# A change to a kernel

A Trainium2 kernel in raw Bass. Each change is traced through the code before it is run; then its result is given, and at the end why.

## The inputs

The reference program's inputs, by name, type and shape:

~~~text
x: float32 [8, 128, 16, 16]
L0_conv_Wq: float32 [128, 128]
L0_conv_bq: float32 [128]
L0_conv_Wk: float32 [128, 128]
L0_conv_bk: float32 [128]
L0_conv_Wv: float32 [128, 128]
L0_conv_bv: float32 [128]
L1_conv_w_in: float32 [256, 128]
L1_conv_b_in: float32 [256]
L1_conv_dw_w: float32 [224, 1, 7, 7]
L1_conv_dw_b: float32 [224]
L1_conv_pw0_w: float32 [64, 32]
L1_conv_pw0_b: float32 [64]
L1_conv_pw1_w: float32 [128, 64]
L1_conv_pw1_b: float32 [128]
L1_conv_w_out: float32 [128, 128]
L1_conv_b_out: float32 [128]
~~~

## The kernel

This version passes the check below.

~~~python
from contextlib import ExitStack
import concourse.bass as bass
from concourse import mybir
F32 = mybir.dt.float32
ALU = mybir.AluOpType
ACT = mybir.ActivationFunctionType
AX_X = mybir.AxisListType.X
C = 128
B, H, W = 8, 16, 16
HW = H * W
S = 4
GN = 4
K = 7
PAD = K // 2
BW = B * W
CH = 512
NCH = 4
IPC = CH // HW
EPS = 1e-5
OFF_BLOCK = -1e30
POOL_CHUNKS = (0, 1, 3)
POOL_RESIDUAL = (1, 2, 3)
ACT_IMAGES = (3, 5, 7)
WARM = (6, 2, 6, 5, 2, 3, 3, 5)
DIMS = (C // 4, C // 2, C)
T = 2
CPT = C // (T * H)
SIDE = C // T
GCH = T * CPT
RCH = T * GCH
ROUNDS = [(s, n) for s in range(3) for n in range(DIMS[s] // RCH)]
NR = len(ROUNDS)
NG = NR * T
SETS = 8 // T
TAP_ORDER = (3, 0, 1, 2, 4, 5, 6)
ROUNDS_OF = [[r for r, (s, _) in enumerate(ROUNDS) if s == st] for st in range(3)]
PW0_AFTER = 9
PW0_TURNS = NCH // T
H0_AFTER = 7
POOL_BACK = 8
EARLY = [("wq", C), ("wk", C), ("wv", C), ("ident", C), ("offmask", C),
         ("bq", 1), ("bk", 1), ("bv", 1), ("b_inA", 1), ("b_inB", 1), ("pw0_b", 1), ("pw1_b", 1),
         ("b_out", 1), ("eps", 1), ("dw_b", NG)]
LATE = [("w_in", 2 * C), ("pw0", DIMS[1]), ("pw1", C), ("w_out", C)]
def columns(layout):
    at, out = 0, {}
    for name, n in layout:
        out[name] = (at, at + n)
        at += n
    return out, at
E_COL, E_N = columns(EARLY)
L_COL, L_N = columns(LATE)
def in_place(n, j, i, c):
    return n * RCH + j + T * (CPT * i + c)
def out_place(n, i, j, c):
    return n * RCH + i + T * (CPT * j + c)
def build(nc, x, gavg, early, late, taps, out):
    with ExitStack() as ctx:
        def sb(name, shape, dt=F32):
            return ctx.enter_context(nc.sbuf_tensor(name, shape, dt))
        def sem(name):
            return ctx.enter_context(nc.semaphore(name))
        x_sb = sb("x_sb", [C, B, H, W])
        x1 = sb("x1", [C, B, H, W])
        x1n = sb("x1n", [C, B, HW])
        g_sb = sb("g_sb", [C, C])
        e_sb = sb("e_sb", [C, E_N])
        l_sb = sb("l_sb", [C, L_N])
        toep = sb("toep", [C, NR, T, K, SIDE])
        abcA = sb("abcA", [C, H, BW])
        abcB = sb("abcB", [C, H, BW])
        cin = sb("cin", [C, NG, BW])
        cout = sb("cout", [C, NG, BW])
        dw = [sb("dw0", [C, H, BW]), sb("dw1", [C, H, BW]), sb("dw2", [C, H, BW])]
        st = sb("st", [C, B, 6])
        colsum = sb("colsum", [C, B, H, S])
        sums = sb("sums", [C, 2, B, H])
        pairs = sb("pairs", [C, len(POOL_CHUNKS) * IPC, HW // 2])
        dev = sb("dev", [C, B, 2])
        dev2 = sb("dev2", [C, B, 2])
        vpart = sb("vpart", [C, B, 2])
        std = sb("std", [C, B])
        warm = sb("warm", [C, 3])
        a1 = sb("a1", [C, B])
        centred = sb("centred", [C, 2, B, H])
        normed = sb("normed", [C, 2, B, H])
        q_sb = sb("q_sb", [C, C])
        k_sb = sb("k_sb", [C, C])
        v_sb = sb("v_sb", [C, C])
        score = sb("score", [C, C])
        nmax = sb("nmax", [C, 1])
        probs = sb("probs", [C, C])
        rsum = sb("rsum", [C, 1])
        rinv = sb("rinv", [C, 1])
        pnorm = sb("pnorm", [C, C])
        pT = sb("pT", [C, C])
        o_sb = sb("o_sb", [C, B, H])
        mdiff = sb("mdiff", [C, B])
        msum = sb("msum", [C, B])
        m2 = sb("m2", [C, B])
        rcen = sb("rcen", [C, B, H])
        rsq = sb("rsq", [C, B])
        within = sb("within", [C, B])
        vbias = sb("vbias", [C, 1])
        xrow = sb("xrow", [C, B, H])
        yrow = sb("yrow", [C, B, H])
        ysum = sb("ysum", [C, B])
        yd = sb("yd", [C, B, H])
        yd2 = sb("yd2", [C, B, H])
        yq = sb("yq", [C, B])
        v2 = sb("v2", [C, B])
        std2 = sb("std2", [C, B])
        mean2 = sb("mean2", [C, B])
        a2 = sb("a2", [C, B])
        b2 = sb("b2", [C, B])
        bank = [ctx.enter_context(nc.psum_tensor(f"bank{i}", [C, CH], F32)) for i in range(8)]
        psM, psV = bank[6], bank[7]
        psQ, psK, psVt, psS = bank[0], bank[1], bank[2], bank[3]
        psP, psO = bank[4], bank[0]
        unread = bank[5]
        def ecol(name, rows=C):
            a, b = E_COL[name]
            return e_sb[0:rows, a:b]
        def lcol(name, rows=C):
            a, b = L_COL[name]
            return l_sb[0:rows, a:b]
        x_in = [sem(f"x_in{i}") for i in range(NCH)]
        gavg_in, early_in, late_in = sem("gavg_in"), sem("early_in"), sem("late_in")
        taps_in = [sem(f"taps_in{r}") for r in range(NR)]
        pairs_done, colsum_pool = sem("pairs_done"), sem("colsum_pool")
        stats_done, mean_ps, vpart_done, var_ps = sem("stats_done"), sem("mean_ps"), sem("vpart_done"), sem("var_ps")
        std_done, std2_done = sem("std_done"), sem("std2_done")
        normed_done, qk_ps, v_ps, q_done, k_done, v_done = (
            sem("normed_done"), sem("qk_ps"), sem("v_ps"), sem("q_done"), sem("k_done"), sem("v_done"))
        score_ps, score_done, exp_done, pnorm_done = sem("score_ps"), sem("score_done"), sem("exp_done"), sem("pnorm_done")
        pT_ps, pT_done, o_ps = sem("pT_ps"), sem("pT_done"), sem("o_ps")
        ysum_done, mean2_ps, v2_done, var2_ps = sem("ysum_done"), sem("mean2_ps"), sem("v2_done"), sem("var2_ps")
        affine_done, vbias_done = sem("affine_done"), sem("vbias_done")
        x1n_dve, x1n_act = sem("x1n_dve"), sem("x1n_act")
        inA_ps, inB_ps, inA_done, inB_done = sem("inA_ps"), sem("inB_ps"), sem("inA_done"), sem("inB_done")
        cin_in = [sem(f"cin_in{g}") for g in range(NG)]
        conv_ps, conv_act, conv_dve = sem("conv_ps"), sem("conv_act"), sem("conv_dve")
        dw_in = [sem(f"dw_in{r}") for r in range(NR)]
        dw_in_act = sem("dw_in_act")
        h0_done, pw0_ps, h1_done, pw1_ps, h2_done, out_ps = (
            sem("h0_done"), sem("pw0_ps"), sem("h1_done"), sem("pw1_ps"), sem("h2_done"), sem("out_ps"))
        o_done, x1_pool, x1_biased = sem("o_done"), sem("x1_pool"), sem("x1_biased")
        y_done = [sem("y_act"), sem("y_dve")]
        stored = sem("stored")
        dve_step = sem("dve_step")
        x1n_need = []
        for k in range(NCH):
            upto = range((k + 1) * IPC)
            x1n_need.append((len([b for b in upto if b not in ACT_IMAGES]), len([b for b in upto if b in ACT_IMAGES])))
        def pair(t, k):
            return t[:, :, k * IPC * W:(k + 1) * IPC * W]
        def image(t, b):
            return t[:, :, b * W:(b + 1) * W]
        def by_image(t, k):
            return pair(t, k).rearrange("p h (b w) -> p b h w", w=W)
        def last_out(b):
            i, at = ((4 + b // IPC, b % IPC * HW) if b < B // 2 else ((6, 7, 0, 1)[b - B // 2], 0))
            return bank[i][:, at:at + HW].rearrange("p (h w) -> p h w", h=H)
        def pw0_bank(k):
            return bank[4 + k]
        def turn(r):
            return r + PW0_TURNS * (r > PW0_AFTER)
        def conv_bank(r, i):
            return bank[turn(r) % SETS * T + i]
        ACT_BANKS, DVE_BANKS = range(T // 2), range(T // 2, T)
        PER = T // 2
        def source(r, j):
            s, n = ROUNDS[r]
            tile, first = ((abcA, DIMS[0]), (abcA, 2 * DIMS[0]), (abcB, 0))[s]
            at = first + in_place(n, j, 0, 0)
            return tile[at:at + T * (GCH - 1) + 1:T]
        def target(r, i):
            s, n = ROUNDS[r]
            at = out_place(n, i, 0, 0)
            return dw[s][at:at + T * (GCH - 1) + 1:T]
        def wait_evicted(eng, r, i):
            if i in ACT_BANKS:
                eng.wait_ge(conv_act, r * PER + i + 1)
            else:
                eng.wait_ge(conv_dve, r * PER + i - PER + 1)
        def send_back(eng, r, i, done):
            wait_evicted(eng, r, i)
            eng.dma_start(target(r, i), cout[:, r * T + i, :]).then_inc(done, 16)
        def wait_back(eng, s):
            for r in ROUNDS_OF[s]:
                eng.wait_ge(dw_in[r], 16 * (T if r < NR - 1 else PER))
            if s == 2:
                eng.wait_ge(dw_in_act, 16 * PER)
        def conv_bias(r, i):
            at = E_COL["dw_b"][0] + r * T + i
            return e_sb[:, at:at + 1]
        block = ctx.enter_context(nc.Block())
        @block.sync
        def _(sp):
            for k in range(NCH):
                sp.dma_start(x_sb[:, k * IPC:(k + 1) * IPC, :, :].rearrange("c b h w -> c b (h w)"),
                             x[k * IPC:(k + 1) * IPC].rearrange("b c h w -> c b (h w)")).then_inc(x_in[k], 16)
            sp.dma_start(e_sb[:, :], early).then_inc(early_in, 16)
            sp.dma_start(l_sb[:, :], late).then_inc(late_in, 16)
            for r in range(NR):
                sp.dma_start(toep[:, r], taps[:, r]).then_inc(taps_in[r], 16)
            for r in range(NR):
                sp.wait_ge(inA_done if ROUNDS[r][0] < 2 else inB_done, NCH)
                for j in range(T):
                    sp.dma_start(cin[:, r * T + j, :], source(r, j)).then_inc(cin_in[r * T + j], 16)
            for r in range(POOL_BACK, NR - 1):
                for i in range(T):
                    send_back(sp, r, i, dw_in[r])
            for i in ACT_BANKS:
                send_back(sp, NR - 1, i, dw_in[NR - 1])
            for first, end, done, n in [(0, 2, 0, 1), (2, 4, 0, 2), (4, 6, 1, 2), (6, 8, 1, 4)]:
                sp.wait_ge(y_done[done], n)
                sp.dma_start(out[first:end].rearrange("b c h w -> c b (h w)"),
                             x1[:, first:end].rearrange("c b h w -> c b (h w)")).then_inc(stored, 16)
            sp.wait_ge(stored, 16 * 4)
        @block.gpsimd
        def _(pool):
            for n, k in enumerate(POOL_CHUNKS):
                im, half = slice(k * IPC, (k + 1) * IPC), slice(n * IPC, (n + 1) * IPC)
                pool.wait_ge(x_in[k], 16)
                xs = x_sb[:, im].rearrange("p b h w -> p (b h w)").rearrange("p (n s) -> p n s", s=2)
                nc.gpsimd.tensor_tensor(pairs[:, half], xs[:, :, 0], xs[:, :, 1], ALU.add).then_inc(pairs_done, 1)
                pool.wait_ge(pairs_done, n + 1)
                ps = pairs[:, half].rearrange("p b n -> p (b n)").rearrange("p (n s) -> p n s", s=2)
                nc.gpsimd.tensor_tensor(colsum[:, im].rearrange("p b h v -> p (b h v)"), ps[:, :, 0], ps[:, :, 1],
                                        ALU.add).then_inc(colsum_pool, 1)
            pool.wait_ge(o_done, 1)
            for k in POOL_RESIDUAL:
                im = slice(k * IPC, (k + 1) * IPC)
                nc.gpsimd.tensor_tensor(
                    x1[:, im].rearrange("p b h w -> p (b h) w"), x_sb[:, im].rearrange("p b h w -> p (b h) w"),
                    o_sb[:, im].rearrange("p b h -> p (b h)").unsqueeze(2).to_broadcast([C, IPC * H, W]),
                    ALU.add).then_inc(x1_pool, 1)
            pool.wait_ge(early_in, 16)
            pool.wait_ge(x1n_dve, B - len(ACT_IMAGES))
            pool.wait_ge(x1n_act, len(ACT_IMAGES))
            pool.wait_ge(x1_pool, len(POOL_RESIDUAL))
            for k in range(NCH):
                im = slice(k * IPC, (k + 1) * IPC)
                nc.gpsimd.tensor_scalar(x1[:, im], x1[:, im], ecol("b_out"), 1.0, ALU.add, ALU.mult
                                        ).then_inc(x1_biased, 1)
            for r in range(POOL_BACK):
                for i in range(T):
                    send_back(pool, r, i, dw_in[r])
        @block.scalar
        def _(act):
            act.dma_start(g_sb[:, :], gavg).then_inc(gavg_in, 16)
            act.wait_ge(gavg_in, 16)
            nc.scalar.activation(warm[:, 0:1], g_sb[:, 0:1], ACT.Sqrt)
            act.wait_ge(early_in, 16)
            act.wait_ge(var_ps, 1)
            nc.scalar.activation(std[:, :], psV[:, 0:B], ACT.Sqrt, bias=ecol("eps")).then_inc(std_done, 1)
            nc.scalar.activation(warm[:, 1:2], g_sb[:, 0:1], ACT.Exp)
            act.wait_ge(qk_ps, 1)
            nc.scalar.activation(q_sb[:, :], psQ[:, 0:C], ACT.Identity, bias=ecol("bq")).then_inc(q_done, 1)
            act.wait_ge(score_done, 1)
            nc.scalar.activation(probs[:, :], score[:, :], ACT.Exp, bias=nmax[:, :], accum_out=rsum[:, :]
                                 ).then_inc(exp_done, 1)
            act.wait_ge(v_ps, 1)
            nc.scalar.copy(v_sb[:, :], psVt[:, 0:C]).then_inc(v_done, 1)
            nc.scalar.activation(warm[:, 2:3], g_sb[:, 0:1], ACT.Sqrt)
            act.wait_ge(var2_ps, 1)
            nc.scalar.activation(std2[:, :], psV[:, 0:B], ACT.Sqrt, bias=ecol("eps"), scale=8.0 / (GN * HW)
                                 ).then_inc(std2_done, 1)
            act.wait_ge(affine_done, 1)
            for b in ACT_IMAGES:
                if b // IPC in POOL_RESIDUAL:
                    act.wait_ge(x1_pool, POOL_RESIDUAL.index(b // IPC) + 1)
                nc.scalar.activation(x1n[:, b, :], x1[:, b, :, :].rearrange("p h w -> p (h w)"), ACT.Identity,
                                     bias=b2[:, b:b + 1], scale=a2[:, b:b + 1]).then_inc(x1n_act, 1)
            for k in range(NCH):
                act.wait_ge(inA_ps, k + 1)
                nc.scalar.activation(by_image(abcA, k), bank[k][:, :].rearrange("p (b h w) -> p b h w", b=IPC, h=H),
                                     ACT.Identity, bias=ecol("b_inA")).then_inc(inA_done, 1)
            for k in range(NCH):
                act.wait_ge(inB_ps, k + 1)
                nc.scalar.activation(by_image(abcB, k), bank[4 + k][:, :].rearrange("p (b h w) -> p b h w", b=IPC, h=H),
                                     ACT.Identity, bias=ecol("b_inB")).then_inc(inB_done, 1)
            for r in range(NR):
                for i in ACT_BANKS:
                    act.wait_ge(conv_ps, r * T + i + 1)
                    nc.scalar.activation(cout[:, r * T + i, :], conv_bank(r, i)[:, 0:BW], ACT.Identity,
                                         bias=conv_bias(r, i)).then_inc(conv_act, 1)
            for i in DVE_BANKS:
                send_back(act, NR - 1, i, dw_in_act)
            for k in range(NCH // 2):
                act.wait_ge(out_ps, (k + 1) * IPC)
                nc.scalar.copy(x1[:, k * IPC:(k + 1) * IPC].rearrange("p b h w -> p (b h w)"), bank[4 + k][:, :]
                               ).then_inc(y_done[0], 1)
        @block.vector
        def _(dve):
            steps = [0]
            def mark(ins):
                steps[0] += 1
                ins.then_inc(dve_step, 1)
                return steps[0]
            def link(ins):
                dve.wait_ge(dve_step, mark(ins))
            for k in range(NCH):
                dve.wait_ge(x_in[k], 16)
                for b in range(k * IPC, (k + 1) * IPC):
                    nc.vector.bn_stats(st[:, b, :], x_sb[:, b, :, :].rearrange("p h w -> p (h w)")
                                       ).then_inc(stats_done, 1)
            def column_sums(k):
                im = slice(k * IPC, (k + 1) * IPC)
                return nc.vector.tensor_reduce(
                    colsum[:, im], x_sb[:, im].rearrange("p b h (v s) -> p b h v s", s=S), AX_X, ALU.add)
            column_sums(2)
            dve.wait_ge(stats_done, B)
            dve.wait_ge(mean_ps, 1)
            link(nc.vector.tensor_tensor(dev[:, :, :], st[:, :, 1:6:3],
                                         psM[:, 0:B].unsqueeze(2).to_broadcast([C, B, 2]), ALU.subtract))
            link(nc.vector.tensor_tensor(dev2[:, :, :], dev[:, :, :], dev[:, :, :], ALU.mult))
            nc.vector.scalar_tensor_tensor(vpart[:, :, :], st[:, :, 2:6:3], 2.0 / HW, dev2[:, :, :],
                                           ALU.mult, ALU.add).then_inc(vpart_done, 1)
            dve.wait_ge(colsum_pool, len(POOL_CHUNKS))
            link(nc.vector.tensor_reduce(
                sums[:, 0, :, :], colsum[:, :, :, :].rearrange("p b (u s) v -> p (b u) v s", s=S), AX_X, ALU.add))
            def centre(half):
                return nc.vector.scalar_tensor_tensor(
                    centred[:, half, :, :], sums[:, half, :, :], 1.0 / H,
                    psM[:, 0:B].unsqueeze(2).to_broadcast([C, B, H]), ALU.mult, ALU.subtract)
            def normalise(half):
                nc.vector.tensor_tensor(normed[:, half, :, :], centred[:, half, :, :],
                                        a1[:, :].unsqueeze(2).to_broadcast([C, B, H]), ALU.mult
                                        ).then_inc(normed_done, 1)
            link(centre(0))
            dve.wait_ge(std_done, 1)
            link(nc.vector.reciprocal(a1[:, :], std[:, :]))
            normalise(0)
            link(nc.vector.tensor_reduce(sums[:, 1, :, :], colsum[:, :, :, :], AX_X, ALU.add))
            dve.wait_ge(early_in, 16)
            dve.wait_ge(qk_ps, 2)
            nc.vector.tensor_scalar(k_sb[:, :], psK[:, 0:C], ecol("bk"), None, ALU.add).then_inc(k_done, 1)
            link(centre(1))
            dve.wait_ge(score_ps, 1)
            link(nc.vector.scalar_tensor_tensor(score[:, :], psS[:, 0:C], float(C) ** -0.5, ecol("offmask"),
                                                ALU.mult, ALU.add))
            nc.vector.tensor_reduce(nmax[:, :], score[:, :], AX_X, ALU.max, negate=True).then_inc(score_done, 1)
            normalise(1)
            nc.vector.tensor_tensor(mdiff[:, :], st[:, :, 1], st[:, :, 4], ALU.subtract)
            nc.vector.tensor_tensor(msum[:, :], st[:, :, 1], st[:, :, 4], ALU.add)
            nc.vector.tensor_tensor(m2[:, :], st[:, :, 2], st[:, :, 5], ALU.add)
            nc.vector.tensor_scalar(vbias[:, :], ecol("bv"), float(W), None, ALU.mult).then_inc(vbias_done, 1)
            dve.wait_ge(exp_done, 1)
            link(nc.vector.reciprocal(rinv[:, :], rsum[:, :]))
            nc.vector.tensor_scalar(pnorm[:, :], probs[:, :], rinv[:, :], None, ALU.mult).then_inc(pnorm_done, 1)
            link(nc.vector.tensor_tensor(mdiff[:, :], mdiff[:, :], mdiff[:, :], ALU.mult))
            nc.vector.scalar_tensor_tensor(m2[:, :], mdiff[:, :], HW / 4.0, m2[:, :], ALU.mult, ALU.add)
            link(nc.vector.scalar_tensor_tensor(rcen[:, :, :], msum[:, :].unsqueeze(2).to_broadcast([C, B, H]),
                                                -W / 2.0, sums[:, 1, :, :], ALU.mult, ALU.add))
            dve.wait_ge(pT_ps, 1)
            nc.vector.tensor_copy(pT[:, :], psP[:, 0:C]).then_inc(pT_done, 1)
            squared = mark(nc.vector.tensor_tensor(rcen[:, :, :], rcen[:, :, :], rcen[:, :, :], ALU.mult))
            dve.wait_ge(vbias_done, 1)
            xrow_there = mark(nc.vector.tensor_scalar(xrow[:, :, :], sums[:, 1, :, :], 1.0 / W, vbias[:, :],
                                                      ALU.mult, ALU.add))
            dve.wait_ge(dve_step, squared)
            rsq_there = mark(nc.vector.tensor_reduce(rsq[:, :], rcen[:, :, :], AX_X, ALU.add))
            dve.wait_ge(o_ps, 1)
            dve.wait_ge(dve_step, xrow_there)
            yrow_there = mark(nc.vector.scalar_tensor_tensor(
                yrow[:, :, :].rearrange("p b h -> p (b h)"), psO[:, 0:C], float(W),
                xrow[:, :, :].rearrange("p b h -> p (b h)"), ALU.mult, ALU.add))
            dve.wait_ge(dve_step, rsq_there)
            within_there = mark(nc.vector.scalar_tensor_tensor(within[:, :], rsq[:, :], -1.0 / W, m2[:, :],
                                                               ALU.mult, ALU.add))
            dve.wait_ge(dve_step, yrow_there)
            nc.vector.tensor_reduce(ysum[:, :], yrow[:, :, :], AX_X, ALU.add).then_inc(ysum_done, 1)
            nc.vector.tensor_scalar(o_sb[:, :, :].rearrange("p b h -> p (b h)"), psO[:, 0:C], ecol("bv"),
                                    float(W), ALU.add, ALU.mult).then_inc(o_done, 1)
            dve.wait_ge(dve_step, within_there)
            nc.vector.tensor_scalar(within[:, :], within[:, :], 0.0, None, ALU.max)
            dve.wait_ge(o_done, 1)
            def residual(k):
                im = slice(k * IPC, (k + 1) * IPC)
                return nc.vector.tensor_tensor(
                    x1[:, im].rearrange("p b h w -> p (b h) w"), x_sb[:, im].rearrange("p b h w -> p (b h) w"),
                    o_sb[:, im].rearrange("p b h -> p (b h)").unsqueeze(2).to_broadcast([C, IPC * H, W]), ALU.add)
            dve.wait_ge(mean2_ps, 1)
            link(nc.vector.scalar_tensor_tensor(yd[:, :, :], psM[:, 0:B].unsqueeze(2).to_broadcast([C, B, H]),
                                                -8.0 / (GN * H), yrow[:, :, :], ALU.mult, ALU.add))
            link(nc.vector.tensor_tensor(yd2[:, :, :], yd[:, :, :], yd[:, :, :], ALU.mult))
            link(nc.vector.tensor_reduce(yq[:, :], yd2[:, :, :], AX_X, ALU.add))
            nc.vector.scalar_tensor_tensor(v2[:, :], yq[:, :], float(W), within[:, :], ALU.mult, ALU.add
                                           ).then_inc(v2_done, 1)
            nc.vector.tensor_scalar(mean2[:, :], psM[:, 0:B], 8.0 / (GN * H), None, ALU.mult)
            link(residual(0))
            dve.wait_ge(std2_done, 1)
            link(nc.vector.reciprocal(a2[:, :], std2[:, :]))
            for b in range(B):
                if b // IPC in POOL_RESIDUAL:
                    dve.wait_ge(x1_pool, POOL_RESIDUAL.index(b // IPC) + 1)
                if b not in ACT_IMAGES:
                    nc.vector.tensor_scalar(x1n[:, b, :], x1[:, b, :, :].rearrange("p h w -> p (h w)"),
                                            mean2[:, b:b + 1], a2[:, b:b + 1], ALU.subtract, ALU.mult
                                            ).then_inc(x1n_dve, 1)
                if b == 0:
                    nc.vector.scalar_tensor_tensor(b2[:, :], psM[:, 0:B], -8.0 / (GN * H), a2[:, :],
                                                   ALU.mult, ALU.mult).then_inc(affine_done, 1)
            for k in range(NCH):
                dve.wait_ge(inA_ps, k + 1)
            def evict(r):
                for i in DVE_BANKS:
                    dve.wait_ge(conv_ps, r * T + i + 1)
                    nc.vector.tensor_scalar(cout[:, r * T + i, :], conv_bank(r, i)[:, 0:BW], conv_bias(r, i), None,
                                            ALU.add).then_inc(conv_dve, 1)
            for r in range(NR):
                evict(r)
                if r == H0_AFTER:
                    dve.wait_ge(inA_done, NCH)
                    wait_back(dve, 0)
                    for k in range(NCH):
                        at = pair(dw[0][0:DIMS[0]], k)
                        nc.vector.tensor_tensor(at, pair(abcA[0:DIMS[0]], k), at, ALU.mult).then_inc(h0_done, 1)
                if r == PW0_AFTER:
                    wait_back(dve, 1)
                    for k in range(NCH):
                        dve.wait_ge(pw0_ps, k + 1)
                        at = pair(dw[1][0:DIMS[1]], k)
                        nc.vector.scalar_tensor_tensor(
                            at, pw0_bank(k)[0:DIMS[1], :].rearrange("p (h n) -> p h n", h=H), ecol("pw0_b", DIMS[1]),
                            at, ALU.add, ALU.mult).then_inc(h1_done, 1)
            wait_back(dve, 2)
            for b in range(B):
                dve.wait_ge(pw1_ps, b // IPC + 1)
                nc.vector.scalar_tensor_tensor(
                    image(dw[2], b), image(bank[b // IPC][:, :].rearrange("p (h n) -> p h n", h=H), b % IPC),
                    ecol("pw1_b"), image(dw[2], b), ALU.add, ALU.mult).then_inc(h2_done, 1)
            dve.wait_ge(x1_biased, NCH)
            for b in range(B // 2, B):
                dve.wait_ge(out_ps, b + 1)
                nc.vector.tensor_tensor(x1[:, b], x1[:, b], last_out(b), ALU.add).then_inc(y_done[1], 1)
        @block.tensor
        def _(pe):
            mm = nc.tensor.matmul
            gavg = g_sb[:, :]
            def keep_warm(n):
                for _ in range(n):
                    mm(unread[:, 0:C], gavg, gavg, start=True, stop=True)
            pe.wait_ge(gavg_in, 16)
            keep_warm(WARM[0])
            pe.wait_ge(stats_done, B)
            mm(psM[:, 0:B], gavg, st[:, :, 1], start=True, stop=False)
            mm(psM[:, 0:B], gavg, st[:, :, 4], start=False, stop=True).then_inc(mean_ps, 1)
            keep_warm(WARM[1])
            pe.wait_ge(vpart_done, 1)
            mm(psV[:, 0:B], gavg, vpart[:, :, 0], start=True, stop=False)
            mm(psV[:, 0:B], gavg, vpart[:, :, 1], start=False, stop=True).then_inc(var_ps, 1)
            keep_warm(WARM[2])
            pe.wait_ge(early_in, 16)
            pe.wait_ge(normed_done, 1)
            mm(psQ[:, 0:C], ecol("wq"), normed[:, 0, :, :], start=True, stop=True).then_inc(qk_ps, 1)
            mm(psK[:, 0:C], ecol("wk"), normed[:, 0, :, :], start=True, stop=True).then_inc(qk_ps, 1)
            pe.wait_ge(q_done, 1)
            pe.wait_ge(k_done, 1)
            mm(psS[:, 0:C], q_sb[:, :], k_sb[:, :], start=True, stop=True).then_inc(score_ps, 1)
            keep_warm(WARM[3])
            pe.wait_ge(normed_done, 2)
            mm(psVt[:, 0:C], normed[:, 1, :, :], ecol("wv"), start=True, stop=True).then_inc(v_ps, 1)
            keep_warm(WARM[4])
            pe.wait_ge(pnorm_done, 1)
            nc.tensor.transpose(psP[:, 0:C], pnorm[:, :], ecol("ident")).then_inc(pT_ps, 1)
            pe.wait_ge(pT_done, 1)
            pe.wait_ge(v_done, 1)
            mm(psO[:, 0:C], v_sb[:, :], pT[:, :], start=True, stop=True).then_inc(o_ps, 1)
            keep_warm(WARM[5])
            pe.wait_ge(ysum_done, 1)
            mm(psM[:, 0:B], gavg, ysum[:, :], start=True, stop=True).then_inc(mean2_ps, 1)
            keep_warm(WARM[6])
            pe.wait_ge(v2_done, 1)
            mm(psV[:, 0:B], gavg, v2[:, :], start=True, stop=True).then_inc(var2_ps, 1)
            keep_warm(WARM[7])
            pe.wait_ge(late_in, 16)
            for b in range(IPC):
                pe.wait_ge(x1n_dve, b + 1)
                ins = mm(bank[0][:, b * HW:(b + 1) * HW], lcol("w_in")[:, 0:C], x1n[:, b, :], start=True, stop=True)
            ins.then_inc(inA_ps, 1)
            for k in range(1, NCH):
                pe.wait_ge(x1n_dve, x1n_need[k][0])
                pe.wait_ge(x1n_act, x1n_need[k][1])
                mm(bank[k][:, :], lcol("w_in")[:, 0:C], x1n[:, k * IPC:(k + 1) * IPC, :], start=True, stop=True
                   ).then_inc(inA_ps, 1)
            for k in range(NCH):
                mm(bank[4 + k][:, :], lcol("w_in")[:, C:2 * C], x1n[:, k * IPC:(k + 1) * IPC, :],
                   start=True, stop=True).then_inc(inB_ps, 1)
            for r in range(NR):
                pe.wait_ge(taps_in[r], 16)
                for j in range(T):
                    pe.wait_ge(cin_in[r * T + j], 16)
                if r == 0:
                    pe.wait_ge(inA_done, NCH)
                elif r == PW0_TURNS:
                    pe.wait_ge(inB_done, NCH)
                before = turn(r) - SETS
                if before > PW0_AFTER:
                    pe.wait_ge(h1_done, NCH)
                elif before >= 0:
                    freed = before
                    wait_evicted(pe, freed, ACT_BANKS[-1])
                    wait_evicted(pe, freed, DVE_BANKS[-1])
                for kx in TAP_ORDER:
                    lo, hi = max(0, PAD - kx), min(W, W + PAD - kx)
                    for j in range(T):
                        for i in range(T):
                            rows = slice(i * SIDE, (i + 1) * SIDE)
                            src = cin[rows, r * T + j, :].rearrange("p (b w) -> p b w", w=W)[:, :, lo + kx - PAD:hi + kx - PAD]
                            dst = conv_bank(r, i)[j * SIDE:(j + 1) * SIDE, 0:BW].rearrange("p (b w) -> p b w", w=W)[:, :, lo:hi]
                            ins = mm(dst, toep[rows, r, j, kx, :], src, start=(kx == TAP_ORDER[0]),
                                     stop=(kx == TAP_ORDER[-1]))
                            if kx == TAP_ORDER[-1] and j == T - 1:
                                ins.then_inc(conv_ps, 1)
                if r == PW0_AFTER:
                    wait_evicted(pe, r + PW0_TURNS - SETS, ACT_BANKS[-1])
                    wait_evicted(pe, r + PW0_TURNS - SETS, DVE_BANKS[-1])
                    for k in range(NCH):
                        pe.wait_ge(h0_done, k + 1)
                        mm(pw0_bank(k)[0:DIMS[1], :], lcol("pw0", DIMS[0]), pair(dw[0][0:DIMS[0]], k),
                           start=True, stop=True).then_inc(pw0_ps, 1)
            for k in range(NCH):
                if k == 0:
                    wait_evicted(pe, NR - 1 - PW0_TURNS, ACT_BANKS[-1])
                    wait_evicted(pe, NR - 1 - PW0_TURNS, DVE_BANKS[-1])
                pe.wait_ge(h1_done, k + 1)
                mm(bank[k][:, :], lcol("pw1", DIMS[1]), pair(dw[1][0:DIMS[1]], k), start=True, stop=True
                   ).then_inc(pw1_ps, 1)
            wait_evicted(pe, NR - 1, ACT_BANKS[-1])
            wait_evicted(pe, NR - 1, DVE_BANKS[-1])
            pe.wait_ge(x1_biased, NCH)
            for k in range(NCH // 2):
                mm(bank[4 + k][:, :], ecol("ident"), x1[:, k * IPC:(k + 1) * IPC].rearrange("p b h w -> p (b h w)"),
                   start=True, stop=False)
            for b in range(B):
                pe.wait_ge(h2_done, b + 1)
                mm(last_out(b), lcol("w_out"), image(dw[2], b), start=(b >= B // 2),
                   stop=(b >= B // 2 or b % IPC == IPC - 1)).then_inc(out_ps, 1)
def kernel(**inputs):
    import numpy as np
    import concourse.bacc as bacc
    from concourse.bass_utils import run_bass_kernel_spmd
    a = {k: np.ascontiguousarray(v) for k, v in inputs.items()}
    L0 = {k[8:]: v for k, v in a.items() if k.startswith("L0_conv_")}
    L1 = {k[8:]: v for k, v in a.items() if k.startswith("L1_conv_")}
    p = np.arange(C)
    same_group = (p[:, None] // GN == p[None, :] // GN)
    same_image = (p[:, None] // H == p[None, :] // H)
    early = np.zeros((C, E_N), np.float32)
    late = np.zeros((C, L_N), np.float32)
    def put(pack, cols, name, block):
        lo, hi = cols[name]
        pack[:block.shape[0], lo:lo + block.shape[1]] = block
    back = [np.zeros(d, np.int64) for d in DIMS]
    taps = np.zeros((T, CPT, H, NR, T, K, CPT, H), np.float32)
    first = np.cumsum((0,) + DIMS)
    for r, (s, n) in enumerate(ROUNDS):
        for i in range(T):
            for j in range(T):
                for c in range(CPT):
                    chan = in_place(n, j, i, c)
                    back[s][out_place(n, i, j, c)] = chan
                    w = L1["dw_w"][first[s] + chan, 0]
                    rows = slice(j * SIDE + c * H, j * SIDE + (c + 1) * H)
                    early[rows, E_COL["dw_b"][0] + r * T + i] = L1["dw_b"][first[s] + chan]
                    for row_out in range(H):
                        for row_in in range(max(0, row_out - PAD), min(H, row_out + PAD + 1)):
                            taps[i, c, row_in, r, j, :, c, row_out] = w[row_in - row_out + PAD]
    taps = taps.reshape(C, NR, T, K, SIDE)
    in_order = np.concatenate([back[0], np.arange(DIMS[0], 2 * C)])
    w_in, b_in = L1["w_in"][in_order], L1["b_in"][in_order]
    pw0_w, pw0_b = L1["pw0_w"][back[1]][:, back[0]], L1["pw0_b"][back[1]]
    pw1_w, pw1_b = L1["pw1_w"][back[2]][:, back[1]], L1["pw1_b"][back[2]]
    w_out = L1["w_out"][:, back[2]]
    gavg = np.where(same_group, np.float32(1 / 8), np.float32(0))
    put(early, E_COL, "eps", np.full((C, 1), EPS, np.float32))
    put(early, E_COL, "ident", np.eye(C, dtype=np.float32))
    put(early, E_COL, "offmask", np.where(same_image, np.float32(0), np.float32(OFF_BLOCK)))
    for name, w in (("wq", L0["Wq"]), ("wk", L0["Wk"]), ("wv", L0["Wv"])):
        put(early, E_COL, name, w.T)
    for name, v in (("bq", L0["bq"]), ("bk", L0["bk"]), ("bv", L0["bv"]), ("b_inA", b_in[:C]),
                    ("b_inB", b_in[C:]), ("pw0_b", pw0_b), ("pw1_b", pw1_b), ("b_out", L1["b_out"])):
        put(early, E_COL, name, v[:, None])
    for name, w in (("w_in", w_in), ("pw0", pw0_w), ("pw1", pw1_w), ("w_out", w_out)):
        put(late, L_COL, name, w.T)
    arrays = {"x": a["x"], "gavg": gavg, "early": early, "late": late, "taps": taps}
    nc = bacc.Bacc("TRN2", target_bir_lowering=False, num_devices=1)
    args = [nc.dram_tensor(f"in_{n}", v.shape, F32, kind="ExternalInput").ap() for n, v in arrays.items()]
    out = nc.dram_tensor("out_0", (B, C, H, W), F32, kind="ExternalOutput").ap()
    build(nc, *args, out)
    r = run_bass_kernel_spmd(nc, [{f"in_{n}": v for n, v in arrays.items()}], core_ids=[0])
    return r.results[0]["out_0"]
~~~

## The check

Each version is built for the chip and then run in the instruction-level simulator with its race detector on. The run must end, and the outputs must be finite and agree with the reference within bounds. A version can fail by a data race, a semaphore race, a deadlock, NaN or inf, wrong values, a read of memory that it has not written, or a refusal by the build. The simulator fills memory that was never written with NaN and refuses most reads of bytes that still belong to an earlier tile.

## Change 1, to the kernel above

~~~diff
--- before.py
+++ after.py
@@ -34,10 +34,11 @@
 SETS = 8 // T
 TAP_ORDER = (3, 0, 1, 2, 4, 5, 6)
 ROUNDS_OF = [[r for r, (s, _) in enumerate(ROUNDS) if s == st] for st in range(3)]
-PW0_AFTER = 9
+PW0_AFTER = 7
 PW0_TURNS = NCH // T
-H0_AFTER = 7
-POOL_BACK = 8
+H0_AFTER = 5
+POOL_BACK = 6
+POOL_INPUTS = 6
 EARLY = [("wq", C), ("wk", C), ("wv", C), ("ident", C), ("offmask", C),
          ("bq", 1), ("bk", 1), ("bv", 1), ("b_inA", 1), ("b_inB", 1), ("pw0_b", 1), ("pw1_b", 1),
          ("b_out", 1), ("eps", 1), ("dw_b", NG)]
@@ -72,6 +73,8 @@
         cin = sb("cin", [C, NG, BW])
         cout = sb("cout", [C, NG, BW])
         dw = [sb("dw0", [C, H, BW]), sb("dw1", [C, H, BW]), sb("dw2", [C, H, BW])]
+        h0 = sb("h0", [C, H, IPC * W])
+        h1 = sb("h1", [C, NCH // 2, H, IPC * W])
         st = sb("st", [C, B, 6])
         colsum = sb("colsum", [C, B, H, S])
         sums = sb("sums", [C, 2, B, H])
@@ -141,6 +144,7 @@
         cin_in = [sem(f"cin_in{g}") for g in range(NG)]
         conv_ps, conv_act, conv_dve = sem("conv_ps"), sem("conv_act"), sem("conv_dve")
         dw_in = [sem(f"dw_in{r}") for r in range(NR)]
+        dw_in_pool = [sem(f"dw_in_pool{r}") for r in range(NR)]
         dw_in_act = sem("dw_in_act")
         h0_done, pw0_ps, h1_done, pw1_ps, h2_done, out_ps = (
             sem("h0_done"), sem("pw0_ps"), sem("h1_done"), sem("pw1_ps"), sem("h2_done"), sem("out_ps"))
@@ -161,8 +165,12 @@
         def last_out(b):
             i, at = ((4 + b // IPC, b % IPC * HW) if b < B // 2 else ((6, 7, 0, 1)[b - B // 2], 0))
             return bank[i][:, at:at + HW].rearrange("p (h w) -> p h w", h=H)
+        def h0_at(k):
+            return h0[k * DIMS[0]:(k + 1) * DIMS[0]]
+        def h1_at(k):
+            return h1[k % 2 * DIMS[1]:(k % 2 + 1) * DIMS[1], k // 2]
         def pw0_bank(k):
-            return bank[4 + k]
+            return bank[k]
         def turn(r):
             return r + PW0_TURNS * (r > PW0_AFTER)
         def conv_bank(r, i):
@@ -183,14 +191,19 @@
                 eng.wait_ge(conv_act, r * PER + i + 1)
             else:
                 eng.wait_ge(conv_dve, r * PER + i - PER + 1)
+        def send_in(eng, r, j):
+            eng.wait_ge(inA_done if ROUNDS[r][0] < 2 else inB_done, NCH)
+            eng.dma_start(cin[:, r * T + j, :], source(r, j)).then_inc(cin_in[r * T + j], 16)
         def send_back(eng, r, i, done):
             wait_evicted(eng, r, i)
             eng.dma_start(target(r, i), cout[:, r * T + i, :]).then_inc(done, 16)
         def wait_back(eng, s):
             for r in ROUNDS_OF[s]:
-                eng.wait_ge(dw_in[r], 16 * (T if r < NR - 1 else PER))
-            if s == 2:
-                eng.wait_ge(dw_in_act, 16 * PER)
+                if r < POOL_BACK:
+                    eng.wait_ge(dw_in_pool[r], 16 * T)
+                else:
+                    eng.wait_ge(dw_in[r], 16 * PER)
+                    eng.wait_ge(dw_in_act if r == NR - 1 else dw_in_pool[r], 16 * PER)
         def conv_bias(r, i):
             at = E_COL["dw_b"][0] + r * T + i
             return e_sb[:, at:at + 1]
@@ -205,14 +218,10 @@
             for r in range(NR):
                 sp.dma_start(toep[:, r], taps[:, r]).then_inc(taps_in[r], 16)
             for r in range(NR):
-                sp.wait_ge(inA_done if ROUNDS[r][0] < 2 else inB_done, NCH)
-                for j in range(T):
-                    sp.dma_start(cin[:, r * T + j, :], source(r, j)).then_inc(cin_in[r * T + j], 16)
-            for r in range(POOL_BACK, NR - 1):
-                for i in range(T):
+                send_in(sp, r, 0)
+            for r in range(POOL_BACK, NR):
+                for i in DVE_BANKS:
                     send_back(sp, r, i, dw_in[r])
-            for i in ACT_BANKS:
-                send_back(sp, NR - 1, i, dw_in[NR - 1])
             for first, end, done, n in [(0, 2, 0, 1), (2, 4, 0, 2), (4, 6, 1, 2), (6, 8, 1, 4)]:
                 sp.wait_ge(y_done[done], n)
                 sp.dma_start(out[first:end].rearrange("b c h w -> c b (h w)"),
@@ -236,6 +245,8 @@
                     x1[:, im].rearrange("p b h w -> p (b h) w"), x_sb[:, im].rearrange("p b h w -> p (b h) w"),
                     o_sb[:, im].rearrange("p b h -> p (b h)").unsqueeze(2).to_broadcast([C, IPC * H, W]),
                     ALU.add).then_inc(x1_pool, 1)
+            for r in range(POOL_INPUTS):
+                send_in(pool, r, 1)
             pool.wait_ge(early_in, 16)
             pool.wait_ge(x1n_dve, B - len(ACT_IMAGES))
             pool.wait_ge(x1n_act, len(ACT_IMAGES))
@@ -246,7 +257,10 @@
                                         ).then_inc(x1_biased, 1)
             for r in range(POOL_BACK):
                 for i in range(T):
-                    send_back(pool, r, i, dw_in[r])
+                    send_back(pool, r, i, dw_in_pool[r])
+            for r in range(POOL_BACK, NR - 1):
+                for i in ACT_BANKS:
+                    send_back(pool, r, i, dw_in_pool[r])
         @block.scalar
         def _(act):
             act.dma_start(g_sb[:, :], gavg).then_inc(gavg_in, 16)
@@ -281,12 +295,14 @@
                 act.wait_ge(inB_ps, k + 1)
                 nc.scalar.activation(by_image(abcB, k), bank[4 + k][:, :].rearrange("p (b h w) -> p b h w", b=IPC, h=H),
                                      ACT.Identity, bias=ecol("b_inB")).then_inc(inB_done, 1)
+            for r in range(POOL_INPUTS, NR):
+                send_in(act, r, 1)
             for r in range(NR):
                 for i in ACT_BANKS:
                     act.wait_ge(conv_ps, r * T + i + 1)
                     nc.scalar.activation(cout[:, r * T + i, :], conv_bank(r, i)[:, 0:BW], ACT.Identity,
                                          bias=conv_bias(r, i)).then_inc(conv_act, 1)
-            for i in DVE_BANKS:
+            for i in ACT_BANKS:
                 send_back(act, NR - 1, i, dw_in_act)
             for k in range(NCH // 2):
                 act.wait_ge(out_ps, (k + 1) * IPC)
@@ -417,14 +433,14 @@
                     wait_back(dve, 0)
                     for k in range(NCH):
                         at = pair(dw[0][0:DIMS[0]], k)
-                        nc.vector.tensor_tensor(at, pair(abcA[0:DIMS[0]], k), at, ALU.mult).then_inc(h0_done, 1)
+                        nc.vector.tensor_tensor(h0_at(k), pair(abcA[0:DIMS[0]], k), at, ALU.mult).then_inc(h0_done, 1)
                 if r == PW0_AFTER:
                     wait_back(dve, 1)
                     for k in range(NCH):
                         dve.wait_ge(pw0_ps, k + 1)
                         at = pair(dw[1][0:DIMS[1]], k)
                         nc.vector.scalar_tensor_tensor(
-                            at, pw0_bank(k)[0:DIMS[1], :].rearrange("p (h n) -> p h n", h=H), ecol("pw0_b", DIMS[1]),
+                            h1_at(k), pw0_bank(k)[0:DIMS[1], :].rearrange("p (h n) -> p h n", h=H), ecol("pw0_b", DIMS[1]),
                             at, ALU.add, ALU.mult).then_inc(h1_done, 1)
             wait_back(dve, 2)
             for b in range(B):
@@ -499,7 +515,7 @@
                     pe.wait_ge(inB_done, NCH)
                 before = turn(r) - SETS
                 if before > PW0_AFTER:
-                    pe.wait_ge(h1_done, NCH)
+                    pe.wait_ge(h1_done, T * (before - PW0_AFTER))
                 elif before >= 0:
                     freed = before
                     wait_evicted(pe, freed, ACT_BANKS[-1])
@@ -520,14 +536,14 @@
                     wait_evicted(pe, r + PW0_TURNS - SETS, DVE_BANKS[-1])
                     for k in range(NCH):
                         pe.wait_ge(h0_done, k + 1)
-                        mm(pw0_bank(k)[0:DIMS[1], :], lcol("pw0", DIMS[0]), pair(dw[0][0:DIMS[0]], k),
+                        mm(pw0_bank(k)[0:DIMS[1], :], lcol("pw0")[k * DIMS[0]:(k + 1) * DIMS[0]], h0_at(k),
                            start=True, stop=True).then_inc(pw0_ps, 1)
             for k in range(NCH):
                 if k == 0:
                     wait_evicted(pe, NR - 1 - PW0_TURNS, ACT_BANKS[-1])
                     wait_evicted(pe, NR - 1 - PW0_TURNS, DVE_BANKS[-1])
                 pe.wait_ge(h1_done, k + 1)
-                mm(bank[k][:, :], lcol("pw1", DIMS[1]), pair(dw[1][0:DIMS[1]], k), start=True, stop=True
+                mm(bank[k][:, :], lcol("pw1")[k % 2 * DIMS[1]:(k % 2 + 1) * DIMS[1]], h1_at(k), start=True, stop=True
                    ).then_inc(pw1_ps, 1)
             wait_evicted(pe, NR - 1, ACT_BANKS[-1])
             wait_evicted(pe, NR - 1, DVE_BANKS[-1])
@@ -584,7 +600,7 @@
     for name, v in (("bq", L0["bq"]), ("bk", L0["bk"]), ("bv", L0["bv"]), ("b_inA", b_in[:C]),
                     ("b_inB", b_in[C:]), ("pw0_b", pw0_b), ("pw1_b", pw1_b), ("b_out", L1["b_out"])):
         put(early, E_COL, name, v[:, None])
-    for name, w in (("w_in", w_in), ("pw0", pw0_w), ("pw1", pw1_w), ("w_out", w_out)):
+    for name, w in (("w_in", w_in), ("pw0", np.tile(pw0_w, (1, 4))), ("pw1", np.tile(pw1_w, (1, 2))), ("w_out", w_out)):
         put(late, L_COL, name, w.T)
     arrays = {"x": a["x"], "gavg": gavg, "early": early, "late": late, "taps": taps}
     nc = bacc.Bacc("TRN2", target_bir_lowering=False, num_devices=1)
~~~

### Trace

1. Hunks in order.
 - Constants: `PW0_AFTER` 9→7, `H0_AFTER` 7→5, `POOL_BACK` 8→6, new `POOL_INPUTS = 6`.
 - New SBUF tiles `h0` [128,16,32] and `h1` [128,2,16,32].
 - New semaphores `dw_in_pool[0..13]`.
 - `h0_at(k)`: partitions 32k to 32k+32. `h1_at(k)`: partition half k%2, slot k//2. `pw0_bank(k)`: bank 4+k → k.
 - `send_in` added; `wait_back` rewritten over `dw_in_pool`, `dw_in`, `dw_in_act`.
 - SP sends `cin` for j=0 only, and returns `DVE_BANKS` of rounds 6..13.
 - Pool sends j=1 for rounds 0..5, returns both banks of rounds 0..5 and `ACT_BANKS` of rounds 6..12.
 - ACT sends j=1 for rounds 6..13, and returns its bank of round 13.
 - DVE writes h0 and h1 out of place.
 - PE: the h1 wait becomes `pe.wait_ge(h1_done, T * (before - PW0_AFTER))`; pw0 and pw1 matmuls read shifted partitions.
 - Host: `pw0` and `pw1` tiled over partitions.

2. Numbers. CPT = 128/32 = 4, SIDE = 64, GCH = 8, RCH = 16. Rounds per stage are 32/16 = 2, 64/16 = 4, 128/16 = 8, so NR = 14: stage 0 is rounds 0–1, stage 1 is 2–5, stage 2 is 6–13. NG = 28, SETS = 4, PW0_TURNS = 2, PER = 1.

3. Space and semaphores. h0 adds 2048 B and h1 4096 B per partition. The largest tiles are toep 50176, dw 24576, x tiles 24576, cin plus cout 28672 and abc 16384, about 144 KB together; the small ones bring the total to roughly 175 KB, well short of the ≈208 KiB the Trainium skill's SBUF page gives. Semaphores go from 113 to 127, against the 256 on the core, of which some are reserved.

4. Host operands. `np.tile(pw0_w, (1, 4))` is (64,128), transposed (128,64): every 32-row block holds the same weights, matching `lcol("pw0")[32k:32k+32]`. `np.tile(pw1_w, (1, 2))` is (128,128), transposed likewise with 64-row blocks. `put` writes block.shape[0] = 128 rows, so rows 32..127 of pw0 are real weights and not zeros.
 The matmul operands for each k start at the same partition, 32k or 64(k%2). Those are row tile starts named by the skill (0/32/64/96).

5. DVE outputs. `h0_at(k)` is 32 partitions starting at a quadrant, from two inputs starting at partition 0 (`abcA[0:32]`, `dw[0]`); the two SBUF inputs share a quadrant. `h1_at(k)` is 64 partitions at 0 or 64 from PSUM and dw1 at 0. Shapes: 32×16×32 and 64×16×32 on both sides. Every slice of h0 (4) and h1 (2×2) is written before PE reads it behind `h0_done`, k+1, and `h1_done`, k+1.

6. Do all the cin pieces still arrive? j=0 comes from SP for rounds 0..13; j=1 comes from Pool for 0..5 and ACT for 6..13. Each `cin_in[r*T+j]` gets one 16. Rounds 0..5 wait on `inA_done` ≥ 4, rounds 6..13 on `inB_done` ≥ 4, by the stage test; ACT's own `inB_done` increments precede its sends. Pool's sends sit before its `x1_biased` work, and `inA_done` depends only on x1n, which depends on `x1_pool`, issued earlier on Pool. No cycle there.

7. Returns. Rounds 0..5: Pool, both banks, 32 on `dw_in_pool[r]`; `wait_back` asks 16*T = 32. Rounds 6..12: SP 16 on `dw_in[r]`, Pool 16 on `dw_in_pool[r]`. Round 13: SP on `dw_in[13]`, ACT on `dw_in_act`, 16 each. All asked values are reached exactly if the rounds run. Each semaphore's full count is awaited, so partial DMA increments cannot satisfy a wait early.

8. DVE placement. After evict(5), `wait_back(dve, 0)` needs rounds 0–1 returned by Pool; their evictions precede. After evict(7), `wait_back(dve, 1)` needs rounds 2–5, all evicted. Neither depends on a later DVE instruction.

9. PSUM turns. `turn(r)` is r up to 7, then r+2. Round 7 is set 3, banks 6,7. Pw0 occupies turns 8 and 9, sets 0 and 1, banks 0..3, matching `bank[k]`. Their last conv users were rounds 4 and 5; PE waits for round 7+2-4 = 5 evicted. That covers both, since ACT and DVE evict in round order.

10. The wait before each round, with `before = turn(r) - 4`:
 - r=8: turn 10, before 6, not above 7: waits for round 6 evicted, banks 4,5. Right.
 - r=9: turn 11, before 7: round 7 evicted. Right.
 - r=10: turn 12, before 8: `h1_done` ≥ 2·1 = 2; banks 0,1 were read by h1 chunks 0,1. Right.
 - r=11: turn 13, before 9: `h1_done` ≥ 4. Right.
 - r=12: turn 14, before 10: still `before > PW0_AFTER`, so `h1_done` ≥ 2·3 = 6.
 - r=13: turn 15, before 11: `h1_done` ≥ 8.

11. Can `h1_done` reach 6? Its only increment is `.then_inc(h1_done, 1)` inside `for k in range(NCH)` under `if r == PW0_AFTER`, run once: 4 in all. With the old `PW0_AFTER = 9` the last two rounds had before 10 and 11, which were precisely the pw0 turns, so nothing lay beyond them. Moving the point two rounds earlier leaves rounds 12 and 13 whose previous tenants are conv rounds 8 and 9 (turns 10, 11), yet the branch still treats them as pw0 turns. PE never passes the wait at r=12.

12. What the others do then. PE has raised `conv_ps` to 24. ACT at round 12 waits for 25; DVE's evict(12) waits for 26. SP and Pool wait on round 12 evictions. `stored` never reaches 64. All engines are stuck, with no other source for the semaphore.

13. Remaining places. Pw1 at k=0 waits for round 11 evicted (13-2), the last conv user of banks 2,3, and rounds 10 before it; that would be right if reached. Rounds up to 11 show no unordered access: h0/h1 are behind their semaphores and pw0's banks behind steps 9 and 10.

14. Forecast. The build operands look legal, and every access up to round 11 is ordered. The wait for `h1_done` ≥ 6 against a maximum of 4 is certain on every schedule and comes before any output store, so a hang is the expected first failure.

Verdict before the run: it deadlocks (chance of passing: 3 in 100).

### Result

The version deadlocked.

~~~text
DeadlockException: Deadlock detected!
simulate(): machine quiescent with 44 timeline(s) still parked — deadlock:
  core 0 I-113: parked on SemWait { wait: SyncWait { sync_type: semaphore, id: 184, ant_name: Some("conv_dve"), wait_mode: sem_ge_imm, wait_value: Some(13), wait_reg: None }, receive_overhead_ns: 0 }
  core 0 I-200: parked on SemWait { wait: SyncWait { sync_type: semaphore, id: 183, ant_name: Some("conv_act"), wait_mode: sem_ge_imm, wait_value: Some(13), wait_reg: None }, receive_overhead_ns: 8 }
  core 0 I-283: parked on SemWait { wait: SyncWait { sync_type: semaphore, id: 182, ant_name: Some("conv_ps"), wait_mode: sem_ge_imm, wait_value: Some(25), wait_reg: None }, receive_overhead_ns: 8 }
  core 0 I-440: parked on SemWait { wait: SyncWait { sync_type: semaphore, id: 182, ant_name: Some("conv_ps"), wait_mode: sem_ge_imm, wait_value: Some(26), wait_reg: None }, receive_overhead_ns: 7 }
  core 0 I-963: parked on SemWait { wait: SyncWait { sync_type: semaphore, id: 216, ant_name: Some("h1_done"), wait_mode: sem_ge_imm, wait_value: Some(6), wait_reg: None }, receive_overhead_ns: 29 }
[cut]
~~~

## Trying a fix

Step 11 found it: the PE timeline I-963 is parked on `h1_done` ≥ 6, whose maximum is 4. The repair must limit `if before > PW0_AFTER:` to turns 8 and 9, and map turns 10 and 11 to evictions of rounds 8 and 9.

~~~diff
--- before.py
+++ after.py
@@ -515,8 +515,8 @@
                     pe.wait_ge(inB_done, NCH)
                 before = turn(r) - SETS
-                if before > PW0_AFTER:
+                if PW0_AFTER < before <= PW0_AFTER + PW0_TURNS:
                     pe.wait_ge(h1_done, T * (before - PW0_AFTER))
                 elif before >= 0:
-                    freed = before
+                    freed = before - PW0_TURNS * (before > PW0_AFTER)
                     wait_evicted(pe, freed, ACT_BANKS[-1])
                     wait_evicted(pe, freed, DVE_BANKS[-1])
~~~

Rounds 12 and 13 now wait for evictions of rounds 8 and 9, the last users of banks 4 to 7. Those counts are 9 and 10, reachable without either later round. Rounds 10 and 11 keep `h1_done` at 2 and 4. No storage or semaphore is added. The remaining risk is a fault in the returns of rounds 12 and 13 or in pw1 through `h1_at`, none of which the hung run reached; their operands and counts look consistent. Chance of passing: 92 in 100.

The patched version passed the check.

The run confirms that rounds 12 and 13 now pass and that the returns and pw1 behind them give right values; the patched version was not run on a chip. The patch cures the fault: each of the two rounds waits for its banks' last readers. It gives up no overlap and no part of the change. No run tested either of its two changed lines alone. By the code, the changed `if` alone would end the hang: rounds 12 and 13 would then wait for the evictions of rounds 10 and 11, which cover those of rounds 8 and 9. The `freed` line keeps the waits no later than the banks need.

## Why change 1 failed

The rule is that a wait on a rotating bank must cover the last read of the bank's previous tenant, and must ask for a count that can be reached before the waiting work. Turns 8 and 9 alone belong to pw0; turns 10 and 11 are conv rounds 8 and 9, whose evictions `conv_act` and `conv_dve` count. The largest `before` is 11 in both versions; in the passing kernel, with `PW0_AFTER = 9`, that was exactly the second pw0 turn, and the wait asked for NCH.

A chip would hang too (not run): the code gives the semaphore no other increment, and the Trainium skill's page on hangs lists unsatisfiable semaphore waits as a cause.

The trace in hindsight. The forecast was right, by the real cause. Step 10 decided it and step 11 closed it by counting the increments. Step 12's predicted waits at 25 and 26 stand in the message. The failing run settles that the build accepted the shifted partition operands of steps 4 and 5 and that PE got through round 11. The rest of steps 7 and 13, beyond round 11, that run does not reach; the patched version passed with those lines unchanged. No step rested on left-out lines.

To carry over. When a change moves the point at which a block of work is spliced into a rotating bank schedule, run the last rounds by hand: check that a one-sided test such as `before > PW0_AFTER` still names only the spliced turns, and that each computed wait value stays within the count of increments.
